# Transformer block: layer norm, grouped-query attention, routed and shared experts

A Trainium2 kernel in raw Bass, and a series of changes to it. Each change is traced through the code, then its result is given.

Five functions run in turn, each with its own buffers and semaphores and one instruction queue per engine: `prepare`, `attention`, `route`, `experts` and `finish`. `prepare` normalises and transposes `x` and splits weights and activations into high and low parts; `attention` loads `xT` once per batch and the packed weights once per key/value head in each batch. `route` loops over four batches, forms the residual, scores the experts, picks the top six, fills fixed slots per expert and computes the shared expert. `experts` gathers rows by slot, runs eight turns of eight experts and adds weighted results into `sums`; `finish` normalises that sum and adds the residual. Order between queues comes from counted semaphores, and order between dependent vector instructions in `route` and `finish` comes mostly from `link`, which increments `chain` on an instruction and waits for that count.

## The inputs

The reference program's inputs, by name, type and shape:

~~~text
L0_attn_x: float32 [4, 1024, 256]
L0_attn_Wq: float32 [2048, 256]
L0_attn_Wk: float32 [512, 256]
L0_attn_Wv: float32 [512, 256]
L0_attn_Wo: float32 [256, 2048]
L0_ffn_gate_w: float32 [256, 64]
L0_ffn_bias: float32 [64]
L0_ffn_w_gate: float32 [64, 256, 96]
L0_ffn_w_up: float32 [64, 256, 96]
L0_ffn_w_down: float32 [64, 96, 256]
L0_ffn_ws_gate: float32 [256, 96]
L0_ffn_ws_up: float32 [256, 96]
L0_ffn_ws_down: float32 [96, 256]
~~~

## The kernel

This version passes the check below. Parts that the changes do not touch are left out, as marked.

~~~python
from contextlib import ExitStack
import numpy as np
import concourse.bass as bass
from concourse import mybir
F32 = mybir.dt.float32
F32R = mybir.dt.float32r
BF16 = mybir.dt.bfloat16
I32 = mybir.dt.int32
ALU = mybir.AluOpType
ACT = mybir.ActivationFunctionType
AX = mybir.AxisListType
P = 128
B, SEQ, HID = 4, 1024, 256
HEADS, KV_HEADS, HD = 16, 4, 128
GROUP = HEADS // KV_HEADS
NT = SEQ // P
NC = HID // P
EPS = 1e-5
NEG = -1e30
WA = NC * 4 * HD
WB = NC * 2 * HD
WO = GROUP * HID
WPACK = WA + WB + WO
STEPS = GROUP * NT
BODY = 2 * STEPS
TURNS = B * KV_HEADS // 2
ROT = 16
UNITS_BEFORE = [0, 1, 2, 3, 4, 6, 8, 10]
UNITS = 12
def prepare(nc, x, wpack, consts, w_split, xT_split, rows, sums):
    with ExitStack() as ctx:
        def sb(name, shape, dt=F32):
            return ctx.enter_context(nc.sbuf_tensor(name, shape, dt))
        def sem(name):
            return ctx.enter_context(nc.semaphore(name))
# ... lines 36 to 44 left out
        banks = [ctx.enter_context(nc.psum_tensor(f"pre_ps{i}", [P, 512], F32)) for i in range(2)]
# ... lines 46 to 58 left out
        def _(pool):
            pool.memset(zeros[:], 0.0).then_inc(zeroed, 1)
            pool.wait_ge(zeroed, 1)
            pool.dma_start(rows[TOKENS:], zeros[0:TRASH, 0:HID + EXPERTS]).then_inc(zeros_out, 16)
            pool.dma_start(sums[0][TOKENS:], zeros[0:TRASH, 0:HID]).then_inc(zeros_out, 16)
            pool.dma_start(sums[1][TOKENS:], zeros[0:TRASH, 0:HID]).then_inc(zeros_out, 16)
            for b in range(B):
                pool.dma_start(sums[1][b * SEQ:(b + 1) * SEQ].rearrange("(p t) n -> p (t n)", p=P), zeros[:]).then_inc(zeros_out, 16)
            pool.wait_ge(zeros_out, 16 * (B + 3))
        units = [(c, half) for half in range(2) for c in range(NC)]
        @block.sync
        def _(sp):
            sp.dma_start(ident[:], consts["ident"]).then_inc(ident_in, 16)
            for b in range(B):
                if b >= 2:
                    sp.wait_ge(xn_done, NT * (b - 1))
                sp.dma_start(x_raw[:, b % 2], x[b].rearrange("(t p) n -> p t n", p=P)).then_inc(x_in[b % 2], 16)
                if b >= 2:
                    sp.wait_ge(w_lo, b - 1)
                sp.dma_start(w_raw[:, b % 2], wpack[b]).then_inc(w_in[b % 2], 16)
            for b in range(B):
                sp.wait_ge(t_lo, len(units) * (b + 1))
                sp.dma_start(xT_split[b], xT[:, b % 2].rearrange("p s c n -> p (s c n)").bitcast(F32)).then_inc(xT_out[b % 2], 16)
                sp.wait_ge(w_lo, b + 1)
                sp.dma_start(w_split[b], w_hl[:, b % 2].rearrange("p s n -> p (s n)").bitcast(F32)).then_inc(w_out[b % 2], 16)
            for i in range(2):
                sp.wait_ge(xT_out[i], 32)
                sp.wait_ge(w_out[i], 32)
        @block.vector
        def _(dve):
            for b in range(B):
                dve.wait_ge(x_in[b % 2], 16 * (b // 2 + 1))
                for t in range(NT):
                    dve.bn_stats(stats[:, b, t], x_raw[:, b % 2, t]).then_inc(stats_done, 1)
                dve.wait_ge(stats_done, NT * (b + 1))
                for t in range(NT):
                    dve.bn_aggr(mv[:, b, t], stats[:, b, t]).then_inc(mv_done, 1)
                dve.wait_ge(mv_done, NT * (b + 1))
                dve.tensor_scalar(var[:, b], mv[:, b, :, 1], EPS, None, ALU.add).then_inc(var_done, 1)
                dve.wait_ge(std_done, b + 1)
                dve.reciprocal(rstd[:, b], std[:, b]).then_inc(rstd_done, 1)
                dve.wait_ge(rstd_done, b + 1)
                if b >= 2:
                    dve.wait_ge(t_ready, len(units) * (b - 1))
                for t in range(NT):
                    dve.tensor_scalar(x_n[:, b % 2, t], x_raw[:, b % 2, t], mv[:, b, t, 0:1], rstd[:, b, t:t + 1],
                                      ALU.subtract, ALU.mult).then_inc(xn_done, 1)
                dve.wait_ge(w_hi, b + 1)
                if b >= 2:
                    dve.wait_ge(w_out[b % 2], 16)
                dve.tensor_tensor(w_hl[:, b % 2, 1], w_raw[:, b % 2], w_hl[:, b % 2, 0].bitcast(F32),
                                  ALU.subtract).then_inc(w_lo, 1)
                for u, (c, half) in enumerate(units):
                    dve.wait_ge(t_hi, len(units) * b + u + 1)
                    cols = slice(512 * half, 512 * half + 512)
                    dve.tensor_tensor(xT[:, b % 2, 1, c, cols], banks[u % 2][:],
                                      xT[:, b % 2, 0, c, cols].bitcast(F32), ALU.subtract).then_inc(t_lo, 1)
        @block.scalar
        def _(act):
            for b in range(B):
                act.wait_ge(var_done, b + 1)
                act.activation(std[:, b], var[:, b], ACT.Sqrt).then_inc(std_done, 1)
                act.wait_ge(w_in[b % 2], 16 * (b // 2 + 1))
                if b >= 2:
                    act.wait_ge(w_out[b % 2], 16)
                act.activation(w_hl[:, b % 2, 0], w_raw[:, b % 2], ACT.Copy).then_inc(w_hi, 1)
                for u, (c, half) in enumerate(units):
                    act.wait_ge(t_ready, len(units) * b + u + 1)
                    if b >= 2 and u == 0:
                        act.wait_ge(xT_out[b % 2], 16)
                    act.activation(xT[:, b % 2, 0, c, 512 * half:512 * half + 512], banks[u % 2][:],
                                   ACT.Copy).then_inc(t_hi, 1)
        @block.tensor
        def _(pe):
            pe.wait_ge(ident_in, 16)
            for b in range(B):
                for u, (c, half) in enumerate(units):
                    n = len(units) * b + u
                    pe.wait_ge(xn_done, NT * b + 4 * half + 4)
                    if n >= 2:
                        pe.wait_ge(t_lo, n - 1)
                    for i in range(4):
                        last = pe.transpose(banks[u % 2][:, i * P:(i + 1) * P],
                                            x_n[:, b % 2, 4 * half + i, c * P:(c + 1) * P], ident[:])
                    last.then_inc(t_ready, 1)
def attention(nc, consts, w_split, xT_split, y_parts):
    with ExitStack() as ctx:
        def sb(name, shape, dt=F32):
            return ctx.enter_context(nc.sbuf_tensor(name, shape, dt))
        def sem(name):
            return ctx.enter_context(nc.semaphore(name))
# ... lines 150 to 170 left out
        inv_sum = sb("inv_sum", [P, 16])
        s_ps = ctx.enter_context(nc.psum_tensor("s_ps", [P, 2, SEQ], F32))
        t_ps = [ctx.enter_context(nc.psum_tensor(f"t_ps{i}", [P, 512], F32)) for i in range(2)]
        av_ps = ctx.enter_context(nc.psum_tensor("av_ps", [P, 512], F32))
        prod_ps = ctx.enter_context(nc.psum_tensor("prod_ps", [P, 512], F32))
        consts_in, bf_done = sem("consts_in"), sem("bf_done")
        xT_in, xT_landed, wa_in, wb_in = sem("xT_in"), sem("xT_landed"), sem("wa_in"), sem("wb_in")
        wo_in = [sem(f"wo_in{i}") for i in range(2)]
        wa_used, wb_used, wo_used = sem("wa_used"), sem("wb_used"), sem("wo_used")
        qkv_ready = sem("qkv_ready")
        bank_read = sem("bank_read")
        rope_added = sem("rope_added")
        qk_ready = sem("qk_ready")
# ... lines 184 to 198 left out
        def tile(k):
            return k % NT
        def units_before(k):
            return (k // NT) * UNITS + UNITS_BEFORE[k % NT]
        def step_units(k):
            blocks = tile(k) + 1
            return [(units_before(k) + u, 4 * u, min(4, blocks - 4 * u)) for u in range((blocks + 3) // 4)]
        AT = {0: ("this", 8), 3: ("this", 9), 6: ("this", 10), 8: ("this", 11),
              11: ("next", 0), 14: ("next", 1), 16: ("next", 2), 19: ("next", 3),
              22: ("next", 4), 24: ("next", 5), 27: ("next", 6), 30: ("next", 7)}
        def produced_at(k):
            if k < 0 or k % STEPS not in AT:
                return None
            when, unit = AT[k % STEPS]
            return k // STEPS + (when == "next"), unit
# ... lines 214 to 221 left out
        def exists(k, turn, last):
            return k >= 0 and not (last and k >= BODY)
        def made(group, last):
            return not (last and group >= 2)
        def destination(group, unit):
            cols = slice(256 * (unit % 4), 256 * (unit % 4) + 256)
            if unit < 4:
                return kT[:, group % 2, 0, cols], kT[:, group % 2, 1, cols], prod_ps[:, 0:256]
            pair = (unit - 4) // 4
            return (qT[:, pair, 0, :, cols], qT[:, pair, 1, :, cols],
                    prod_ps[:].rearrange("p (h n) -> p h n", h=2))
        @block.sync
        def _(sp):
            for dst, name in ((ident, "ident"), (cos_t, "cos"), (sin_t, "sin")):
                sp.dma_start(dst[:], consts[name]).then_inc(consts_in, 16)
            sp.dma_start(ident_bf[:], consts["ident_bf"]).then_inc(consts_in, 16)
            sp.dma_start(mask_bf[:], consts["mask_bf"]).then_inc(consts_in, 16)
            with sp.Fori(0, B) as b:
                sp.wait_ge(qkv_ready, b * (4 * UNITS))
                sp.dma_start(xT[:].rearrange("p s c n -> p (s c n)").bitcast(F32), xT_split[b]).then_inc(xT_in, 16)
                sp.wait_ge(xT_in, b * 16 + 16)
                sp.sem_inc(xT_landed, 1)
                for g in range(KV_HEADS):
                    src = w_split[g].rearrange("p (s n) -> p s n", s=2)
                    sp.wait_ge(wa_used, b * 4 + g)
                    sp.dma_start(w_a[:].rearrange("p s c n -> p s (c n)").bitcast(F32), src[:, :, 0:WA]).then_inc(wa_in, 16)
                    sp.wait_ge(wb_used, b * 4 + g)
                    sp.dma_start(w_b[:].rearrange("p s c n -> p s (c n)").bitcast(F32), src[:, :, WA:WA + WB]).then_inc(wb_in, 16)
                    if g < 2:
                        sp.wait_ge(wo_used, b * 4 + g - 1 if g else b * 4)
                    else:
                        sp.wait_ge(wo_used, b * 4 + g - 1)
                    sp.dma_start(w_o[:, g % 2].rearrange("p s h n -> p s (h n)").bitcast(F32),
                                 src[:, :, WA + WB:WPACK]).then_inc(wo_in[g % 2], 16)
        @block.tensor
        def _(pe):
            pe.wait_ge(consts_in, 5 * 16)
            def project(group, unit, turn):
                wait(pe, qk_lo, turn, 2 * UNITS, UNITS * group + unit)
                if unit in (0, 4):
                    wait(pe, wa_in, turn, 32, 16 * (group + 1))
                if unit == 8:
                    wait(pe, wb_in, turn, 32, 16 * (group + 1))
                w = w_b if unit >= 8 else w_a
                cols = slice(2 * HD, 4 * HD) if 4 <= unit < 8 else slice(0, 2 * HD)
# ... lines 267 to 359 left out
        def _(dve):
            dve.wait_ge(consts_in, 5 * 16)
            def rope(group, unit, turn):
# ... lines 363 to 366 left out
                if unit < 4:
# ... lines 368 to 372 left out
                    hi, lo = (v[:, group % 2, s, 2 * j:2 * j + 2] for s in range(2))
                    dve.tensor_copy(hi, src[:, :, HD:2 * HD]).then_inc(v_hi, 1)
                    wait(dve, v_hi, turn, 8, 4 * group + j + 1)
                    dve.tensor_tensor(lo, src[:, :, HD:2 * HD], hi.bitcast(F32), ALU.subtract).then_inc(bank_read, 1)
                else:
                    src = prod_ps[:].rearrange("p (t h n) -> p t h n", t=2, h=2)
# ... lines 379 to 382 left out
            def qk_low(group, unit, turn):
                wait(dve, qk_hi, turn, 2 * UNITS, UNITS * group + unit + 1)
                hi, lo, src = destination(group, unit)
                dve.tensor_tensor(lo, src, hi.bitcast(F32), ALU.subtract).then_inc(qk_lo, 1)
            def row_max(k, turn):
                wait(dve, scores_ready, turn, BODY, k + 1)
                dve.reduce_max(neg_max[:, k % 16:k % 16 + 1], s_ps[:, k % 2, 0:(tile(k) + 1) * P], AX.X,
                               negate=True).then_inc(max_ready, 1)
# ... lines 391 to 438 left out
        def _(act):
            def qk_high(group, unit, turn):
# ... lines 441 to 447 left out
                hi, _, src = destination(group, unit)
                act.activation(hi, src, ACT.Copy).then_inc(qk_hi, 1)
            def exponentials(k, turn):
                width = (tile(k) + 1) * P
# ... lines 452 to 482 left out
        def _(pool):
            def rope_add(group, unit, turn):
                n = UNITS * group + unit
                wait(pool, bank_read, turn, 2 * UNITS, n + 1)
                wait(pool, qk_ready, turn, 2 * UNITS, n)
                width = 256 if unit < 4 else 512
                out, c, s = (a[:, 0:width].rearrange("p (m n) -> p m n", n=HD) for a in (roped, rope_c, rope_s))
                half = HD // 2
                pool.tensor_tensor(out[:, :, 0:half], c[:, :, 0:half], s[:, :, half:HD], ALU.add)
                pool.tensor_tensor(out[:, :, half:HD], c[:, :, half:HD], s[:, :, 0:half], ALU.add).then_inc(rope_added, 1)
            def store(n, turn):
                p = n % 4
                wait(pool, y_done, turn, 32, n + 1)
                pool.dma_start(y_parts[turn + n // 32, :, 2 * p:2 * p + 2], y[:, 2 * p:2 * p + 2]).then_inc(y_out[p], 16)
            def slot(k, turn, last):
                now = produced_at(k)
                if now and made(now[0], last):
                    rope_add(*now, turn)
                if k % 2 == 0 and k >= 4 and exists(k - 4, turn, last) and ((k - 4) // 2) % 32 >= 28:
                    store((k - 4) // 2, turn)
            for unit in range(8):
                rope_add(0, unit, 0)
            program(pool, slot)
            for p in range(4):
                pool.wait_ge(y_out[p], 16 * TURNS)
TRASH = 48
EXPERTS, TOP, FF = 64, 6, 96
GROUPS_R, TOP_GROUPS = 8, 4
SLOTS = 48
SCALE = 2.5
TOKENS = B * SEQ
BLOCKS = EXPERTS * SLOTS // P
ROW = HID + EXPERTS
RSQRT_STEPS = 4
LINKS = 74
class Links:
    def __init__(self, eng, semaphore, turn, per_turn):
        self.eng, self.semaphore, self.turn, self.per_turn, self.n = eng, semaphore, turn, per_turn, 0
    def __call__(self, instruction):
        instruction.then_inc(self.semaphore, 1)
        self.n += 1
        self.eng.wait_ge(self.semaphore, self.turn * self.per_turn + self.n)
def layer_norm(dve, link, out, src, tmp, settled):
    stats, mv, var, guess, a = tmp
    tiles = src.shape[1]
    for t in range(tiles):
        last = dve.bn_stats(stats[:, t], src[:, t])
    link(last)
    settled()
    for t in range(tiles):
        last = dve.bn_aggr(mv[:, t], stats[:, t])
    link(last)
    link(dve.tensor_scalar(var[:], mv[:, :, 1], EPS, None, ALU.add))
    link(dve.tensor_scalar(guess[:].bitcast(I32), var[:].bitcast(I32), 1, None, ALU.arith_shift_right))
    link(dve.tensor_scalar(guess[:].bitcast(I32), guess[:].bitcast(I32), -1.0, float(0x5F3759DF), ALU.mult, ALU.add))
    for _ in range(RSQRT_STEPS):
        link(dve.tensor_tensor(a[:], guess[:], guess[:], ALU.mult))
        link(dve.tensor_tensor(a[:], a[:], var[:], ALU.mult))
        link(dve.tensor_scalar(a[:], a[:], -0.5, 1.5, ALU.mult, ALU.add))
        link(dve.tensor_tensor(guess[:], guess[:], a[:], ALU.mult))
    for t in range(tiles):
        last = dve.tensor_scalar(out[:, t], src[:, t], mv[:, t, 0:1], guess[:, t:t + 1], ALU.subtract, ALU.mult)
    link(last)
def route(nc, x, y_parts, consts, x1_rows, rows, y_rows, slot_info):
    with ExitStack() as ctx:
        def sb(name, shape, dt=F32):
            return ctx.enter_context(nc.sbuf_tensor("r_" + name, shape, dt))
        def sem(name):
            return ctx.enter_context(nc.semaphore("r_" + name))
        def psum(name):
            return ctx.enter_context(nc.psum_tensor("r_" + name, [P, 512], F32))
# ... lines 554 to 586 left out
        one_hot = sb("one_hot", [P, 2, SLOTS, EXPERTS], BF16)
        th_s, act_s = sb("th_s", [FF, SEQ]), sb("act_s", [FF, SEQ])
        h_s = sb("h_s", [FF, SEQ])
        y_s = sb("y_s", [P, NT, HID])
        info = sb("info", [P, BLOCKS, 3])
        t_ps = [psum("t_ps0"), psum("t_ps1")]
        logit_ps, count_ps, info_ps, gate_ps, up_ps, down_ps = (psum(n) for n in
                                                                ("logit", "count", "info_ps", "gate_ps", "up_ps", "down_ps"))
        consts_in = sem("consts_in")
        x_in, ya_in, yb_in, x1_out, row_out, y_out = (sem(n) for n in ("x_in", "ya_in", "yb_in", "x1_out", "row_out", "y_out"))
        chain = sem("chain")
        zeroed, waited = sem("zeroed"), sem("waited")
        x1_done, x2_done, row_done = sem("x1_done"), sem("x2_done"), sem("row_done")
        t_ready, t_read = sem("t_ready"), sem("t_read")
        logits_ready, tanh_done = sem("logits_ready"), sem("tanh_done")
        selected_done, count_ready, hot_done, hot_used = sem("selected_done"), sem("count_ready"), sem("hot_done"), sem("hot_used")
        gate_ready, up_ready, gate_tanh, h_done, down_ready, down_read = (
            sem(n) for n in ("gate_ready", "up_ready", "gate_tanh", "h_done", "down_ready", "down_read"))
        info_read, info_out = sem("info_read"), sem("info_out")
        block = ctx.enter_context(nc.Block())
        NCONST = 10
        HALVES = SEQ // 512
        @block.sync
        def _(sp):
            for dst, name in ((ident, "ident"), (gate_w, "gate_w"), (bias, "bias"), (lower, "lower"), (tri, "tri"),
                              (ones, "ones"), (token, "token"), (slot_c, "slot_c"), (ws_in, "ws_in"), (ws_down, "ws_down")):
                sp.dma_start(dst[:], consts[name]).then_inc(consts_in, 16)
            with sp.Fori(0, B) as b:
                sp.wait_ge(x1_done, b)
                sp.dma_start(ya[:], y_parts[b * 2]).then_inc(ya_in, 16)
                sp.dma_start(yb[:], y_parts[b * 2 + 1]).then_inc(yb_in, 16)
                sp.dma_start(xb[:], x[b].rearrange("(t p) n -> p t n", p=P)).then_inc(x_in, 16)
                sp.wait_ge(x1_done, b + 1)
                sp.dma_start(x1_rows[b], x1[:]).then_inc(x1_out, 16)
                sp.wait_ge(row_done, b + 1)
                sp.dma_start(rows[bass.ds(b * SEQ, SEQ), :].rearrange("(t p) n -> p t n", p=P), row[:]).then_inc(row_out, 16)
                sp.wait_ge(down_read, b * (NT // 2) + NT // 2)
                sp.dma_start(y_rows[bass.ds(b * SEQ, SEQ), :].rearrange("(t p) n -> p t n", p=P), y_s[:]).then_inc(y_out, 16)
            sp.wait_ge(info_read, 1)
            sp.dma_start(slot_info, info[:]).then_inc(info_out, 16)
            for s, n in ((x1_out, B), (row_out, B), (y_out, B), (info_out, 1)):
                sp.wait_ge(s, 16 * n)
        @block.vector
        def _(dve):
            PER = LINKS
            def settled():
                dve.sem_inc(waited, 1)
            dve.memset(zeros[:], 0.0)
            dve.memset(before[:], 0.0)
            dve.memset(before_bf[:], 0.0).then_inc(zeroed, 1)
            dve.wait_ge(consts_in, 16 * NCONST)
            dve.wait_ge(zeroed, 1)
            with dve.Fori(0, B) as b:
                link = Links(dve, chain, b, PER)
                dve.wait_ge(ya_in, b * 16 + 16)
                dve.wait_ge(yb_in, b * 16 + 16)
                dve.wait_ge(x1_out, b * 16)
                link(dve.tensor_tensor(ya[:], ya[:], yb[:], ALU.add))
                layer_norm(dve, link, ya, ya, norm_tmp, settled)
                dve.wait_ge(x_in, b * 16 + 16)
                dve.tensor_tensor(x1[:], ya[:], xb[:], ALU.add).then_inc(x1_done, 1)
                dve.wait_ge(x1_done, b + 1)
                dve.wait_ge(row_out, b * 16)
                layer_norm(dve, link, row[:, :, 0:HID], x1, norm_tmp, settled)
                dve.sem_inc(x2_done, 1)
                dve.wait_ge(tanh_done, b + 1)
                link(dve.tensor_scalar(score[:], th[:], 0.5, 0.5, ALU.mult, ALU.add))
                link(dve.tensor_tensor(biased[:], score[:], bias[:].unsqueeze(1).broadcast_to([P, NT, EXPERTS]), ALU.add))
                v8 = biased[:].rearrange("p t (g n) -> p (t g) n", g=GROUPS_R)
                dve.tensor_tensor(hi1[:], v8[:, :, 0:4], v8[:, :, 4:8], ALU.max)
# ... lines 657 to 668 left out
                own = gs.unsqueeze(3).broadcast_to([P, NT, GROUPS_R, GROUPS_R])
                square = lambda a: a[:].rearrange("p t (g h) -> p t g h", g=GROUPS_R)
                dve.tensor_tensor(square(at_least), other, own, ALU.is_ge)
                link(dve.tensor_tensor(square(above), other, own, ALU.is_gt))
                link(dve.tensor_tensor(at_least[:], at_least[:], above[:], ALU.subtract))
                link(dve.tensor_tensor(at_least[:], at_least[:], lower[:].unsqueeze(1).broadcast_to([P, NT, 64]), ALU.mult))
                link(dve.tensor_tensor(at_least[:], at_least[:], above[:], ALU.add))
                link(dve.tensor_reduce(group_rank[:].rearrange("p (t g) -> p t g", t=NT), square(at_least), AX.X, ALU.add))
                link(dve.tensor_scalar(group_rank[:], group_rank[:], TOP_GROUPS - 0.5, NEG, ALU.is_gt, ALU.mult))
                link(dve.tensor_tensor(masked[:].rearrange("p t (g n) -> p (t g) n", g=GROUPS_R), v8,
                                       group_rank[:].unsqueeze(2).broadcast_to([P, NT * GROUPS_R, 8]), ALU.add))
                settled()
                for t in range(NT):
                    last = dve.max(top8[:, t], masked[:, t])
                link(last)
                link(dve.memset(top8[:, :, TOP:8], NEG))
                settled()
                for t in range(NT):
                    last = dve.match_replace(replaced[:, t], top8[:, t], masked[:, t], NEG)
                link(last)
                dve.wait_ge(count_ready, b)
                link(dve.tensor_tensor(selected[:], masked[:], replaced[:], ALU.not_equal))
                dve.tensor_copy(selected_bf[:], selected[:]).then_inc(selected_done, 1)
                link(dve.tensor_tensor(weight[:], score[:], selected[:], ALU.mult))
                link(dve.tensor_reduce(weight_sum[:], weight[:], AX.X, ALU.add))
                link(dve.reciprocal(weight_inv[:], weight_sum[:]))
                link(dve.tensor_scalar(weight_inv[:], weight_inv[:], SCALE, None, ALU.mult))
                dve.tensor_tensor(row[:, :, HID:ROW], weight[:], weight_inv[:].unsqueeze(2).broadcast_to([P, NT, EXPERTS]),
                                  ALU.mult).then_inc(row_done, 1)
                for half in range(HALVES):
                    cols = slice(512 * half, 512 * half + 512)
                    dve.wait_ge(gate_tanh, b * HALVES + half + 1)
                    link(dve.scalar_tensor_tensor(act_s[:, cols], th_s[:, cols], 1.0, gate_ps[0:FF], ALU.add, ALU.mult))
                    dve.wait_ge(up_ready, b * HALVES + half + 1)
                    dve.wait_ge(down_ready, b * (NT // 2))
                    dve.scalar_tensor_tensor(h_s[:, cols], act_s[:, cols], 0.5, up_ps[0:FF], ALU.mult, ALU.mult).then_inc(h_done, 1)
                link(dve.tensor_scalar(taken[:], selected[:], -4096.0, 4096.0, ALU.mult, ALU.add))
                dve.wait_ge(count_ready, b + 1)
                dve.wait_ge(hot_used, b * NT)
                dve.tensor_tensor(position[:], count_ps[:].rearrange("p (t e) -> p t e", t=NT), taken[:], ALU.add)
                link(dve.tensor_reduce(here[:], selected[:].rearrange("p t e -> p e t"), AX.X, ALU.add))
                link(dve.tensor_tensor(before[:], before[:], here[:], ALU.add))
                link(dve.tensor_copy(before_bf[:], before[:]))
                for t in range(NT):
                    if t >= 2:
                        dve.wait_ge(hot_used, b * NT + t - 1)
                    dve.tensor_tensor(one_hot[:, t % 2], slot_c[:], position[:, t].unsqueeze(1).broadcast_to([P, SLOTS, EXPERTS]),
                                      ALU.is_equal).then_inc(hot_done, 1)
                assert link.n == PER, link.n
            dve.wait_ge(hot_used, B * NT)
            dve.tensor_copy(info[:], info_ps[:, 0:BLOCKS * 3].rearrange("p (n k) -> p n k", k=3)).then_inc(info_read, 1)
        @block.scalar
        def _(act):
            with act.Fori(0, B) as b:
                for u in range(4):
                    c, half = u % 2, u // 2
                    act.wait_ge(t_ready, b * 4 + u + 1)
                    act.activation(x2T[:, c, 512 * half:512 * half + 512], t_ps[u % 2][:], ACT.Copy).then_inc(t_read, 1)
                act.wait_ge(logits_ready, b + 1)
                act.activation(th[:], logit_ps[:].rearrange("p (t e) -> p t e", t=NT), ACT.Tanh, scale=0.5).then_inc(tanh_done, 1)
                for half in range(HALVES):
                    act.wait_ge(gate_ready, b * HALVES + half + 1)
                    act.activation(th_s[:, 512 * half:512 * half + 512], gate_ps[0:FF], ACT.Tanh, scale=0.5).then_inc(gate_tanh, 1)
                act.wait_ge(y_out, b * 16)
                for u in range(NT // 2):
                    act.wait_ge(down_ready, b * (NT // 2) + u + 1)
                    act.activation(y_s[:, 2 * u:2 * u + 2], down_ps[:].rearrange("p (t n) -> p t n", t=2), ACT.Copy).then_inc(down_read, 1)
        @block.tensor
        def _(pe):
            pe.wait_ge(consts_in, 16 * NCONST)
            pe.wait_ge(zeroed, 1)
            pe.matmul(info_ps[:, 0:BLOCKS * 3], ones[:], zeros[:], start=True, stop=True)
            with pe.Fori(0, B) as b:
# ... lines 742 to 755 left out
                for half in range(HALVES):
                    cols = slice(512 * half, 512 * half + 512)
                    pe.wait_ge(h_done, b * HALVES + half)
                    for k, (bank, ready) in enumerate(((gate_ps, gate_ready), (up_ps, up_ready))):
                        for c in range(NC):
# ... lines 761 to 777 left out
                for u in range(NT // 2):
                    pe.wait_ge(h_done, b * HALVES + u // 2 + 1)
                    pe.wait_ge(down_read, b * (NT // 2) + u)
                    for i in range(2):
                        t = 2 * u + i
                        last = pe.matmul(down_ps[:, i * HID:(i + 1) * HID], h_s[:, t * P:(t + 1) * P], ws_down[:], start=True, stop=True)
                    last.then_inc(down_ready, 1)
def experts(nc, consts, rows, slot_info, slot_rows, slot_weights, expert_w, sums):
    with ExitStack() as ctx:
        def sb(name, shape, dt=F32):
            return ctx.enter_context(nc.sbuf_tensor("e_" + name, shape, dt))
        def sem(name):
            return ctx.enter_context(nc.semaphore("e_" + name))
        def psum(name):
            return ctx.enter_context(nc.psum_tensor("e_" + name, [P, 512], F32))
        TURN = 8
        N_TURNS = EXPERTS // TURN
        PACK_IN, PACK = 2 * NC * FF, 2 * NC * FF + HID
        GATHERS = 6
# ... lines 797 to 826 left out
        UNITS_T = 2 * BLOCKS // 4
        @block.sync
        def _(sp):
            for dst, src in ((ident, consts["ident"]), (diag, consts["diag"]), (trash, consts["trash"]), (info, slot_info)):
                sp.dma_start(dst[:], src).then_inc(consts_in, 16)
            def load(e, parity):
                w = expert_w[bass.ds(e, TURN)] if not isinstance(e, int) else expert_w[e:e + TURN]
                sp.dma_start(w_in[:, parity], w[:, :, 0:PACK_IN].rearrange("e p n -> p e n")).then_inc(wi_in[parity], 16)
                sp.dma_start(w_down[:, parity], w[:, 0:FF, PACK_IN:PACK].rearrange("e p n -> p e n")).then_inc(wd_in[parity], 16)
            load(0, 0)
            load(TURN, 1)
            sp.wait_ge(by_slot_done, 1)
            sp.dma_start(slot_rows.rearrange("(n p) -> n p", p=P), rows_by_slot[:]).then_inc(slots_out, 16)
            sp.wait_ge(by_slot_done, 2)
            sp.dma_start(slot_weights.rearrange("(n p) -> n p", p=P), w_by_slot[:]).then_inc(slots_out, 16)
            sp.wait_ge(slots_out, 32)
            sp.dma_start(dest[:], slot_rows.rearrange("(c e) -> c e", e=EXPERTS)).then_inc(dest_in, 16)
            sp.dma_start(w_dest[:], slot_weights.rearrange("(c e) -> c e", e=EXPERTS)).then_inc(dest_in, 16)
            with sp.Fori(0, N_TURNS // 2 - 1) as i:
                for parity in range(2):
                    sp.wait_ge(y_ready, i * TURN + (parity + 1) * (TURN // 2))
                    load(i * (2 * TURN) + (2 + parity) * TURN, parity)
        @block.gpsimd
        def _(pool):
            pool.wait_ge(row_ready, 1)
            for n in range(BLOCKS):
                pool.indirect_dma_start(gathered[:, n], None, rows, bass.IndirectOffsetOnAxis(row_i[:, n:n + 1], 0),
                                        bounds_check=TOKENS + TRASH - 1, oob_is_err=False).then_inc(gathered_in[n // GATHERS], 16)
            pool.wait_ge(dest_in, 32)
            for e in range(EXPERTS):
                if e % 2 == 0:
                    pool.wait_ge(y_read, e // 2 + 1)
                if e >= 2:
                    pool.wait_ge(added[e % 2], 16 * (e // 2))
                pool.indirect_dma_start(sums[e % 2], bass.IndirectOffsetOnAxis(dest[:, e:e + 1], 0), y[:, (e // TURN) % 2, e % TURN], None,
                                        bounds_check=TOKENS + TRASH - 1, compute_op=ALU.add).then_inc(added[e % 2], 16)
            for i in range(2):
                pool.wait_ge(added[i], 16 * EXPERTS // 2)
        @block.vector
        def _(dve):
            link = Links(dve, chain, 0, 0)
            dve.wait_ge(consts_in, 4 * 16)
            link(dve.scalar_tensor_tensor(row_f[:], info[:, :, 1], float(P), info[:, :, 0], ALU.mult, ALU.add))
            link(dve.tensor_tensor(row_f[:], row_f[:], trash[:], ALU.subtract))
            link(dve.tensor_tensor(row_f[:], row_f[:], info[:, :, 2], ALU.mult))
            link(dve.tensor_tensor(row_f[:], row_f[:], trash[:], ALU.add))
            dve.tensor_copy(row_i[:], row_f[:]).then_inc(row_ready, 1)
            dve.wait_ge(by_slot_ready, 1)
            dve.tensor_copy(rows_by_slot[:], gate_ps[0:BLOCKS, 0:P]).then_inc(by_slot_done, 1)
            for g in range(BLOCKS // GATHERS):
                dve.wait_ge(gathered_in[g], 16 * GATHERS)
            link(dve.tensor_tensor(own_w[:], gathered[:, :, HID:ROW], diag[:].unsqueeze(1).broadcast_to([P, BLOCKS, EXPERTS]), ALU.mult))
            dve.tensor_reduce(w_slot[:], own_w[:], AX.X, ALU.add).then_inc(w_ready, 1)
            dve.wait_ge(by_slot_ready, 2)
            dve.tensor_copy(w_by_slot[:], up_ps[0:BLOCKS, 0:P]).then_inc(by_slot_done, 1)
            with dve.Fori(0, N_TURNS) as i:
                dve.wait_ge(tanh_done, i + 1)
                dve.scalar_tensor_tensor(a[:], th[:], 1.0, gate_ps[0:FF, 0:TURN * SLOTS], ALU.add, ALU.mult).then_inc(chain, 1)
                dve.wait_ge(chain, i + 6)
                dve.wait_ge(up_ready, i + 1)
                dve.wait_ge(y_ready, i * (TURN // 2))
                dve.scalar_tensor_tensor(h[:], a[:], 0.5, up_ps[0:FF, 0:TURN * SLOTS], ALU.mult, ALU.mult).then_inc(h_done, 1)
        @block.scalar
        def _(act):
            for u in range(UNITS_T):
                act.wait_ge(t_ready, u + 1)
                c, n = u % 2, 4 * (u // 2)
                act.activation(xsT[:, c, :, 2 * n:2 * n + 8].rearrange("p e c -> p c e"),
                               t_ps[u % 2][:].rearrange("p (c e) -> p c e", e=EXPERTS), ACT.Copy).then_inc(t_read, 1)
            act.wait_ge(dest_in, 32)
            with act.Fori(0, N_TURNS // 2) as i:
                for parity in range(2):
                    act.wait_ge(gate_ready, i * 2 + parity + 1)
                    act.wait_ge(h_done, i * 2 + parity)
                    act.activation(th[:], gate_ps[0:FF, 0:TURN * SLOTS], ACT.Tanh, scale=0.5).then_inc(tanh_done, 1)
                    for q in range(2):
                        act.wait_ge(added[q], i * (16 * TURN))
                    for u in range(TURN // 2):
                        act.wait_ge(y_ready, i * TURN + parity * (TURN // 2) + u + 1)
                        for q in range(2):
                            last = act.activation(y[:, parity, 2 * u + q], y_ps[u % 2][0:SLOTS, q * HID:(q + 1) * HID], ACT.Copy,
                                                  scale=w_dest[:, bass.ds(i * (2 * TURN) + parity * TURN + 2 * u + q, 1)])
                        last.then_inc(y_read, 1)
        @block.tensor
        def _(pe):
            pe.wait_ge(consts_in, 4 * 16)
            pe.wait_ge(row_ready, 1)
            pe.transpose(gate_ps[0:BLOCKS, 0:P], row_f[:], ident[:]).then_inc(by_slot_ready, 1)
            for u in range(UNITS_T):
                c, n = u % 2, 4 * (u // 2)
                for g in range((n + 3) // GATHERS + 1):
                    pe.wait_ge(gathered_in[g], 16 * GATHERS)
                if u >= 2:
                    pe.wait_ge(t_read, u - 1)
                for k in range(4):
                    last = pe.transpose(t_ps[u % 2][:, k * P:(k + 1) * P], gathered[:, n + k, c * P:(c + 1) * P], ident[:])
                last.then_inc(t_ready, 1)
            pe.wait_ge(w_ready, 1)
            pe.transpose(up_ps[0:BLOCKS, 0:P], w_slot[:], ident[:]).then_inc(by_slot_ready, 1)
            pe.wait_ge(t_read, UNITS_T)
            pe.wait_ge(by_slot_done, 2)
            with pe.Fori(0, N_TURNS // 2) as i:
                for parity in range(2):
                    pe.wait_ge(wi_in[parity], i * 16 + 16)
                    pe.wait_ge(h_done, i * 2 + parity)
                    for k, (bank, ready) in enumerate(((gate_ps, gate_ready), (up_ps, up_ready))):
                        for e in range(TURN):
                            for c in range(NC):
                                col = (k * NC + c) * FF
                                slots = xsT[:, c, bass.ds(i * (2 * TURN) + parity * TURN + e, 1)].rearrange("p e c -> p (e c)")
                                last = pe.matmul(bank[0:FF, e * SLOTS:(e + 1) * SLOTS], w_in[:, parity, e, col:col + FF], slots,
                                                 start=(c == 0), stop=(c == NC - 1))
                        last.then_inc(ready, 1)
                    pe.wait_ge(wd_in[parity], i * 16 + 16)
                    pe.wait_ge(h_done, i * 2 + parity + 1)
                    for u in range(TURN // 2):
                        pe.wait_ge(y_read, i * TURN + parity * (TURN // 2) + max(u - 1, 0))
                        for q in range(2):
                            e = 2 * u + q
                            last = pe.matmul(y_ps[u % 2][0:SLOTS, q * HID:(q + 1) * HID], h[:, e * SLOTS:(e + 1) * SLOTS],
                                             w_down[:, parity, e], start=True, stop=True)
                        last.then_inc(y_ready, 1)
def finish(nc, x1_rows, sums, out):
    with ExitStack() as ctx:
        def sb(name, shape, dt=F32):
            return ctx.enter_context(nc.sbuf_tensor("f_" + name, shape, dt))
        def sem(name):
            return ctx.enter_context(nc.semaphore("f_" + name))
# ... lines 955 to 961 left out
        def _(sp):
            for b in range(B):
                sp.dma_start(m0[:, b], tiles(sums[0][b * SEQ:(b + 1) * SEQ])).then_inc(loaded[b], 16)
                sp.dma_start(m1[:, b], tiles(sums[1][b * SEQ:(b + 1) * SEQ])).then_inc(loaded[b], 16)
                sp.dma_start(x1[:, b], x1_rows[b]).then_inc(loaded[b], 16)
            for b in range(B):
                sp.wait_ge(done, b + 1)
                sp.dma_start(out[b].rearrange("(t p) n -> p t n", p=P), x1[:, b]).then_inc(stored, 16)
            sp.wait_ge(stored, 16 * B)
        @block.gpsimd
        def _(pool):
            for b in range(B):
                pool.wait_ge(loaded[b], 48)
                pool.tensor_tensor(m0[:, b], m0[:, b], m1[:, b], ALU.add).then_inc(summed, 1)
        @block.vector
        def _(dve):
            link = Links(dve, chain, 0, 0)
            for b in range(B):
                dve.wait_ge(summed, b + 1)
                layer_norm(dve, link, m0[:, b], m0[:, b], tmp, lambda: None)
                dve.tensor_tensor(x1[:, b], x1[:, b], m0[:, b], ALU.add).then_inc(done, 1)
def build(nc, args, out):
    x, wpack = args["x"], args["wpack"]
    w_split = nc.dram_tensor("w_split", (KV_HEADS, P, 2 * WPACK), F32).ap()
    xT_split = nc.dram_tensor("xT_split", (B, P, 2 * NC * SEQ), F32).ap()
    y_parts = nc.dram_tensor("y_parts", (TURNS, P, NT, HID), F32).ap()
    x1_rows = nc.dram_tensor("x1_rows", (B, P, NT, HID), F32).ap()
    rows = nc.dram_tensor("rows", (TOKENS + TRASH, ROW), F32).ap()
    sums = [nc.dram_tensor(f"sums{i}", (TOKENS + TRASH, HID), F32).ap() for i in range(2)]
    slot_info = nc.dram_tensor("slot_info", (P, BLOCKS, 3), F32).ap()
    slot_rows = nc.dram_tensor("slot_rows", (EXPERTS * SLOTS,), I32).ap()
    slot_weights = nc.dram_tensor("slot_weights", (EXPERTS * SLOTS,), F32).ap()
    prepare(nc, x, wpack, args, w_split, xT_split, rows, sums)
    attention(nc, args, w_split, xT_split, y_parts)
    route(nc, x, y_parts, args, x1_rows, rows, sums[0], slot_info)
    experts(nc, args, rows, slot_info, slot_rows, slot_weights, args["expert_w"], sums)
    finish(nc, x1_rows, sums, out)
# ... lines 999 to 1002 left out
    def halves(w):
        return w.reshape(-1, HD // 2, 2, HID).transpose(0, 2, 1, 3).reshape(-1, HD, HID)
# ... lines 1005 to 1044 left out
def kernel(**inputs):
# ... lines 1046 to 1049 left out
    args = {n: nc.dram_tensor(f"in_{n}", a.shape, mybir.dt.from_np(a.dtype), kind="ExternalInput").ap()
            for n, a in arrays.items()}
    out = nc.dram_tensor("out", (B, SEQ, HID), F32, kind="ExternalOutput").ap()
# ... lines 1053 to 1056 left out
~~~

## The check

Each version is built for the chip and then run in the instruction-level simulator with its race detector on. The run must end, and the outputs must be finite and agree with the reference within bounds. A version can fail by a data race (a PSUM bank conflict among them), a semaphore race, a deadlock, NaN or inf, wrong values, a read of memory that it has not written, or a refusal by the build. The simulator fills memory that was never written with NaN and refuses most reads of bytes that still belong to an earlier tile.

## Change 1, to the kernel above

This one passes the check and is taken as given; a later change starts from it.

~~~diff
--- before.py
+++ after.py
@@ -174,7 +174,7 @@
         av_ps = ctx.enter_context(nc.psum_tensor("av_ps", [P, 512], F32))
         prod_ps = ctx.enter_context(nc.psum_tensor("prod_ps", [P, 512], F32))
         consts_in, bf_done = sem("consts_in"), sem("bf_done")
-        xT_in, xT_landed, wa_in, wb_in = sem("xT_in"), sem("xT_landed"), sem("wa_in"), sem("wb_in")
+        xT_in, wa_in, wb_in = sem("xT_in"), sem("wa_in"), sem("wb_in")
         wo_in = [sem(f"wo_in{i}") for i in range(2)]
         wa_used, wb_used, wo_used = sem("wa_used"), sem("wb_used"), sem("wo_used")
         qkv_ready = sem("qkv_ready")
@@ -238,9 +238,9 @@
             sp.dma_start(mask_bf[:], consts["mask_bf"]).then_inc(consts_in, 16)
             with sp.Fori(0, B) as b:
                 sp.wait_ge(qkv_ready, b * (4 * UNITS))
+                sp.wait_ge(xT_in, 0)
                 sp.dma_start(xT[:].rearrange("p s c n -> p (s c n)").bitcast(F32), xT_split[b]).then_inc(xT_in, 16)
                 sp.wait_ge(xT_in, b * 16 + 16)
-                sp.sem_inc(xT_landed, 1)
                 for g in range(KV_HEADS):
                     src = w_split[g].rearrange("p (s n) -> p s n", s=2)
                     sp.wait_ge(wa_used, b * 4 + g)
@@ -595,7 +595,7 @@
         consts_in = sem("consts_in")
         x_in, ya_in, yb_in, x1_out, row_out, y_out = (sem(n) for n in ("x_in", "ya_in", "yb_in", "x1_out", "row_out", "y_out"))
         chain = sem("chain")
-        zeroed, waited = sem("zeroed"), sem("waited")
+        zeroed = sem("zeroed")
         x1_done, x2_done, row_done = sem("x1_done"), sem("x2_done"), sem("row_done")
         t_ready, t_read = sem("t_ready"), sem("t_read")
         logits_ready, tanh_done = sem("logits_ready"), sem("tanh_done")
@@ -630,7 +630,7 @@
         def _(dve):
             PER = LINKS
             def settled():
-                dve.sem_inc(waited, 1)
+                dve.wait_ge(zeroed, 1)
             dve.memset(zeros[:], 0.0)
             dve.memset(before[:], 0.0)
             dve.memset(before_bf[:], 0.0).then_inc(zeroed, 1)
~~~

## Change 2, to the kernel above

~~~diff
--- before.py
+++ after.py
@@ -240,7 +240,6 @@
                 sp.wait_ge(qkv_ready, b * (4 * UNITS))
                 sp.dma_start(xT[:].rearrange("p s c n -> p (s c n)").bitcast(F32), xT_split[b]).then_inc(xT_in, 16)
                 sp.wait_ge(xT_in, b * 16 + 16)
-                sp.sem_inc(xT_landed, 1)
                 for g in range(KV_HEADS):
                     src = w_split[g].rearrange("p (s n) -> p s n", s=2)
                     sp.wait_ge(wa_used, b * 4 + g)
~~~

The change deletes the sync queue's increment of `xT_landed` in `attention` and keeps the semaphore's allocation. Two things are to be checked: whether no engine waits for `xT_landed` to reach a count above zero, and whether the wait on `xT_in` ahead of the `w_a` load still orders the landing of `xT` before the matmuls that `wa_in` releases.

`xT_landed` stays allocated and now stays at 0. The waits printed at the head of the tensor queue's `project` name `qk_lo`, `wa_in` and `wb_in`; the sync queue's own waits name `qkv_ready`, `xT_in`, `wa_used`, `wb_used` and `wo_used`. In the printed code the deleted line is the one use of `xT_landed` besides its allocation, so a count of 0 starves none of these waits.

`sp.wait_ge(xT_in, b * 16 + 16)` stands where it stood, directly after the `xT` load. Batch 0 waits for 16 and batch 3 for 64, with one load of 16 per batch, so each wait covers exactly its own load. The sync queue reaches the `w_a` load, whose completion adds 16 to `wa_in`, only when that wait has passed. `project` takes `w_a` at unit 0 only after `wait(pe, wa_in, turn, 32, 16 * (group + 1))`. The chain `xT_in`, then `wa_in`, then the matmuls is complete without the increment, and `xT` is in place before the tensor engine reads it.

Verdict: it passes the check.

Result: the version passed the check.

## Change 3, to the kernel above

~~~diff
--- before.py
+++ after.py
@@ -677,12 +677,10 @@
                 link(dve.tensor_scalar(group_rank[:], group_rank[:], TOP_GROUPS - 0.5, NEG, ALU.is_gt, ALU.mult))
                 link(dve.tensor_tensor(masked[:].rearrange("p t (g n) -> p (t g) n", g=GROUPS_R), v8,
                                        group_rank[:].unsqueeze(2).broadcast_to([P, NT * GROUPS_R, 8]), ALU.add))
-                settled()
                 for t in range(NT):
                     last = dve.max(top8[:, t], masked[:, t])
                 link(last)
                 link(dve.memset(top8[:, :, TOP:8], NEG))
-                settled()
                 for t in range(NT):
                     last = dve.match_replace(replaced[:, t], top8[:, t], masked[:, t], NEG)
                 link(last)
~~~

The change deletes the two `settled()` calls that stand before the `dve.max` and `dve.match_replace` loops in `route`, so `waited` is incremented less often in each turn. Two things are to be checked: whether the `link` waits order the writes of `masked` and `top8` before these loops read them, and whether no instruction waits for a count of `waited` that includes the removed increments.

`masked` is written by a `tensor_tensor` inside `link(...)`, which adds 1 to `chain` and makes the vector queue wait for that count, so the write is complete before the first `dve.max`. The eight `dve.max` writes of `top8[:, t]` end in `link(last)`. The page "VectorE: DVE Perf Modes" of the Trainium skill states that a semaphore wait or one intervening vector instruction removes a stale same-engine read; the last `max` has the wait, and the seven before it have both. `link(dve.memset(top8[:, :, TOP:8], NEG))` then waits for its own write of columns 6 and 7. `dve.match_replace` therefore reads a finished `top8` and `masked`.

`settled()` is `dve.sem_inc(waited, 1)`, an increment attached to no vector instruction and followed by no wait, so it held neither loop back. Each turn loses two increments of `waited`; the two made through `layer_norm` remain. No printed line waits for `waited`, so the smaller count blocks none of them. `settled()` does not call `link`, so `link.n` still meets `assert link.n == PER, link.n` with 74, and the `chain` counts of every turn stay aligned.

Verdict: it passes the check.

Result: the version passed the check.

## Change 4, on top of change 1

~~~diff
--- before.py
+++ after.py
@@ -238,7 +238,6 @@
             sp.dma_start(mask_bf[:], consts["mask_bf"]).then_inc(consts_in, 16)
             with sp.Fori(0, B) as b:
                 sp.wait_ge(qkv_ready, b * (4 * UNITS))
-                sp.wait_ge(xT_in, 0)
                 sp.dma_start(xT[:].rearrange("p s c n -> p (s c n)").bitcast(F32), xT_split[b]).then_inc(xT_in, 16)
                 sp.wait_ge(xT_in, b * 16 + 16)
                 for g in range(KV_HEADS):
@@ -522,13 +521,12 @@
         instruction.then_inc(self.semaphore, 1)
         self.n += 1
         self.eng.wait_ge(self.semaphore, self.turn * self.per_turn + self.n)
-def layer_norm(dve, link, out, src, tmp, settled):
+def layer_norm(dve, link, out, src, tmp):
     stats, mv, var, guess, a = tmp
     tiles = src.shape[1]
     for t in range(tiles):
         last = dve.bn_stats(stats[:, t], src[:, t])
     link(last)
-    settled()
     for t in range(tiles):
         last = dve.bn_aggr(mv[:, t], stats[:, t])
     link(last)
@@ -629,8 +627,6 @@
         @block.vector
         def _(dve):
             PER = LINKS
-            def settled():
-                dve.wait_ge(zeroed, 1)
             dve.memset(zeros[:], 0.0)
             dve.memset(before[:], 0.0)
             dve.memset(before_bf[:], 0.0).then_inc(zeroed, 1)
@@ -642,12 +638,12 @@
                 dve.wait_ge(yb_in, b * 16 + 16)
                 dve.wait_ge(x1_out, b * 16)
                 link(dve.tensor_tensor(ya[:], ya[:], yb[:], ALU.add))
-                layer_norm(dve, link, ya, ya, norm_tmp, settled)
+                layer_norm(dve, link, ya, ya, norm_tmp)
                 dve.wait_ge(x_in, b * 16 + 16)
                 dve.tensor_tensor(x1[:], ya[:], xb[:], ALU.add).then_inc(x1_done, 1)
                 dve.wait_ge(x1_done, b + 1)
                 dve.wait_ge(row_out, b * 16)
-                layer_norm(dve, link, row[:, :, 0:HID], x1, norm_tmp, settled)
+                layer_norm(dve, link, row[:, :, 0:HID], x1, norm_tmp)
                 dve.sem_inc(x2_done, 1)
                 dve.wait_ge(tanh_done, b + 1)
                 link(dve.tensor_scalar(score[:], th[:], 0.5, 0.5, ALU.mult, ALU.add))
@@ -677,12 +673,10 @@
                 link(dve.tensor_scalar(group_rank[:], group_rank[:], TOP_GROUPS - 0.5, NEG, ALU.is_gt, ALU.mult))
                 link(dve.tensor_tensor(masked[:].rearrange("p t (g n) -> p (t g) n", g=GROUPS_R), v8,
                                        group_rank[:].unsqueeze(2).broadcast_to([P, NT * GROUPS_R, 8]), ALU.add))
-                settled()
                 for t in range(NT):
                     last = dve.max(top8[:, t], masked[:, t])
                 link(last)
                 link(dve.memset(top8[:, :, TOP:8], NEG))
-                settled()
                 for t in range(NT):
                     last = dve.match_replace(replaced[:, t], top8[:, t], masked[:, t], NEG)
                 link(last)
@@ -871,8 +865,6 @@
             link(dve.tensor_tensor(row_f[:], row_f[:], info[:, :, 2], ALU.mult))
             link(dve.tensor_tensor(row_f[:], row_f[:], trash[:], ALU.add))
             dve.tensor_copy(row_i[:], row_f[:]).then_inc(row_ready, 1)
-            dve.wait_ge(by_slot_ready, 1)
-            dve.tensor_copy(rows_by_slot[:], gate_ps[0:BLOCKS, 0:P]).then_inc(by_slot_done, 1)
             for g in range(BLOCKS // GATHERS):
                 dve.wait_ge(gathered_in[g], 16 * GATHERS)
             link(dve.tensor_tensor(own_w[:], gathered[:, :, HID:ROW], diag[:].unsqueeze(1).broadcast_to([P, BLOCKS, EXPERTS]), ALU.mult))
@@ -978,7 +970,7 @@
             link = Links(dve, chain, 0, 0)
             for b in range(B):
                 dve.wait_ge(summed, b + 1)
-                layer_norm(dve, link, m0[:, b], m0[:, b], tmp, lambda: None)
+                layer_norm(dve, link, m0[:, b], m0[:, b], tmp)
                 dve.tensor_tensor(x1[:, b], x1[:, b], m0[:, b], ALU.add).then_inc(done, 1)
 def build(nc, args, out):
     x, wpack = args["x"], args["wpack"]
~~~

The change removes the `xT_in` wait at 0, every `settled` call and parameter, and the vector copy into `rows_by_slot` with its `by_slot_ready` wait and `by_slot_done` increment. Two things are to be checked: whether the `link` waits alone order `layer_norm` and the `top8` steps, and whether `by_slot_done` reaches each awaited count with `rows_by_slot` written before its store.

`layer_norm` has `link(last)` after the `bn_stats` loop and again after the `bn_aggr` loop, and `link` raises `chain` and waits for that count. `masked`, the `max` loop and the `memset` of `top8` end in `link` too. In the version it starts from, `settled` waited for `zeroed` at 1, already met ahead of the loop, and the `xT_in` wait at 0 was always met. Their removal lets nothing run early.

`rows_by_slot` loses its writer, the copy from `gate_ps[0:BLOCKS, 0:P]`. The copy into `w_by_slot` still waits for `by_slot_ready` at 2, which the two transposes reach, and raises `by_slot_done` from 0 to 1. `sp.wait_ge(by_slot_done, 1)` now passes on the wrong copy. The sync queue stores `rows_by_slot[:]`, which `experts` never wrote and whose space earlier functions' tensors can have used, and the simulator refuses that read.

A second fault lies behind it: `by_slot_done` ends at 1, so `sp.wait_ge(by_slot_done, 2)` and `pe.wait_ge(by_slot_done, 2)` would never pass. The store precedes that sync wait, so the bad read is met first.

Verdict: it reads memory that it has not written, or goes out of bounds.

Result: the version read memory that it had not written, or went out of bounds.

~~~text
RuntimeError: Attempt to read data for sbuf tensor e_rows_by_slot (id: 105) accessed memory that's potentially conflicting with
  - r_x1 (line 547, 
~~~
